# Two-layer patch model forward pass with token routing, attention and experts

A Trainium2 kernel in raw Bass, and a series of changes to it. Each change is traced through the code, then its result is given.

The kernel runs a batch of 32 images of 1025 tokens as a sequence of phases: embedding, norms, a gate, token selection, an MLP, a recurrence, attention, and a router with experts. Activations are kept mainly in SBUF in `H` and `XN`, with 64 features for each of two token halves on 128 partitions, and most phases loop over the images in pairs with two buffers `k`. Each engine has its own instruction stream inside an `nc.Block()`, and only counting semaphores order them; `sem_inc` calls give some counts a head start for buffers that begin free. In `attention_phase` each of the four compute engines walks the same list, `MAIN` or `TAIL`, of scores, weighted sums and delayed `"d"`, `"r"` and `"o"` entries that normalise and project each third of the tokens. The softmax reciprocal is the exponential of a negated logarithm, refined on GpSimd by a Newton step that uses the constant tile `two`.

## The inputs

The reference program's inputs, by name, type and shape:

~~~text
x: float32 [32, 1, 224, 224]
cls_tok: float32 [1, 1, 64]
L0_tok_W: float32 [64, 49]
L0_tok_b: float32 [64]
L0_tok_pos: float32 [1, 1024, 64]
L0_attn_wq: float32 [64, 64]
L0_attn_wk: float32 [64, 64]
L0_attn_wv: float32 [64, 64]
L0_attn_wa: float32 [64, 128]
L0_attn_wg: float32 [64, 64]
L0_attn_wo: float32 [64, 64]
L0_attn_gn_weight: float32 [64]
L0_attn_gn_bias: float32 [64]
L0_attn_bias: float32 [64]
L0_ffn_attention_mask: float32 [8, 1, 1, 1024]
L0_ffn_wr: float32 [64, 1]
L0_ffn_br: float32 [1]
L0_ffn_w1: float32 [64, 256]
L0_ffn_b1: float32 [256]
L0_ffn_w2: float32 [256, 64]
L0_ffn_b2: float32 [64]
L1_attn_W_ih: float32 [64, 64]
L1_attn_W_hh: float32 [64, 64]
L1_attn_b_ih: float32 [64]
L1_attn_b_hh: float32 [64]
L1_ffn_ln1_w: float32 [64]
L1_ffn_ln2_w: float32 [64]
L1_ffn_wq: float32 [64, 64]
L1_ffn_wk: float32 [32, 64]
L1_ffn_wv: float32 [32, 64]
L1_ffn_wo: float32 [64, 64]
L1_ffn_router_w: float32 [8, 64]
L1_ffn_w1: float32 [8, 170, 64]
L1_ffn_w2: float32 [8, 64, 170]
L1_ffn_w3: float32 [8, 170, 64]
~~~

## The kernel

This version passes the check below. Parts that the changes do not touch are left out, as marked.

~~~python
import numpy as np
import concourse.bass as bass
from concourse import mybir
from contextlib import ExitStack
F32 = mybir.dt.float32
BF16 = mybir.dt.bfloat16
ALU = mybir.AluOpType
ACT = mybir.ActivationFunctionType
AX = mybir.AxisListType
B = 32
D = 64
T = 1025
CH = 257
HP = 2 * CH
TP = 2 * HP
PD = 49
KSEL = 511
NH, NKV, HD = 4, 2, 16
TB, NTB = 114, 9
SB, NSB = 128, 8
TC, NTC = 342, 3
TQ = TC * NTC
NE, HID = 8, 170
NTL = -(-NE * HID // 128)
RB = 103
NEG = -1.0e30
LOWEST = -3.4028234663852886e38
HUGE = 3.0e38
TERMS = [(0, 0), (0, 1), (1, 0), (1, 1), (0, 2), (2, 0)]
NT = len(TERMS)
class Place:
# ... lines 32 to 35 left out
    def sb(self, ctx, name, shape, dt=F32):
        return ctx.enter_context(self.nc.sbuf_tensor(name, shape, dt))
    def ps(self, ctx, name, shape, dt=F32):
        return ctx.enter_context(self.nc.psum_tensor(name, shape, dt))
    def sem(self, name):
        self.used.append(self.sems.enter_context(self.nc.semaphore(name)))
        return self.used[-1]
# ... lines 43 to 46 left out
            def _(sp):
                for s in used:
                    sp.sem_clear(s)
# ... lines 50 to 70 left out
        def _(sp):
            for dst, src in dmas:
                sp.dma_start(dst, src).then_inc(ready, 16)
            sp.wait_ge(ready, 16 * len(dmas))
# ... lines 75 to 88 left out
            def _(sp):
                with sp.Fori(0, B // 2) as j:
                    for k in range(2):
                        i = 2 * j + k
                        sp.wait_ge(patch_free, i + 1)
                        sp.dma_start(patch[k][:], patches[:, i, :, :]).then_inc(patch_ready[k], 16)
            @block.tensor
            def _(pe):
                pe.sem_inc(patch_free, 2)
                with pe.Fori(0, B // 2) as j:
                    for k in range(2):
                        i = 2 * j + k
                        pe.wait_ge(patch_ready[k], 16 * j + 16)
                        pe.wait_ge(emb_free, i + 1)
                        last = mm2(nc, emb[k], wtok[:], patch[k])
                        last.then_inc(emb_ready, 1)
                        pe.wait_ge(emb_ready, i + 1)
                        pe.sem_inc(patch_free, 1)
# ... lines 107 to 120 left out
def norm_phase(nc, P, name, cst, src, dst, eps, centre, spill=None):
    with ExitStack() as c:
# ... lines 123 to 130 left out
        with nc.Block() as block:
            if spill is not None:
                @block.sync
                def _(sp):
                    sp.dma_start(spill, src[:].rearrange("p b c n -> p (b c n)")).then_inc(spilled, 16)
                    sp.wait_ge(spilled, 16)
            def staged(eng, first, second):
                first(0, 0)
                with eng.Fori(0, B // 2 - 1) as j:
                    for k in range(2):
                        first(2 * j + k + 1, 1 - k)
                        second(2 * j + k, k)
                first(B - 1, 1)
                second(B - 2, 0)
                second(B - 1, 1)
            @block.tensor
            def _(pe):
                def centre_it(i, k):
                    if centre:
                        pe.wait_ge(copied, i + 1)
                        mm2(nc, cen[k], cst["centre"], src[:, i, :, :]).then_inc(centred, 1)
                def variance(i, k):
                    pe.wait_ge(squared, i + 3)
                    pe.wait_ge(var_read, i + 1)
                    mm2(nc, var[k], cst["average"], sq[k]).then_inc(var_ready, 1)
                staged(pe, centre_it, variance)
            @block.scalar
            def _(act):
                def square(i, k):
                    if centre:
                        act.wait_ge(copied, i + 3)
                        nc.scalar.activation(sq[k][:], dst[:, i, :, :], ACT.Square).then_inc(squared, 1)
                def root(i, k):
                    act.wait_ge(var_ready, i + 1)
                    nc.scalar.activation(lg[k][:], var[k][:, :, 0:CH], ACT.Ln, bias=eps).then_inc(var_read, 1)
                    act.wait_ge(var_read, i + 3)
                    act.wait_ge(normed, i + 1)
                    nc.scalar.activation(rs[k][:], lg[k][:], ACT.Exp, scale=-0.5).then_inc(rstd_ready, 1)
                act.preload_act_table_set("natural_log_exp_and_others")
                act.sem_inc(var_read, 2)
                staged(act, square, root)
            @block.vector
            def _(dve):
                def take(i, k):
                    if centre:
                        dve.wait_ge(centred, i + 1)
                        nc.vector.tensor_copy(dst[:, i, :, :], cen[k][:, :, 0:CH]).then_inc(copied, 1)
                    else:
                        dve.wait_ge(normed, i + 1)
                        nc.vector.tensor_tensor(sq[k][:], src[:, i, :, :], src[:, i, :, :], ALU.mult)\
                            .then_inc(squared, 1)
                def scale(i, k):
                    dve.wait_ge(rstd_ready, i + 1)
                    left = (dst if centre else src)[:, i, :, :]
                    nc.vector.tensor_tensor(dst[:, i, :, :], left, rs[k][:], ALU.mult).then_inc(normed, 1)
                dve.sem_inc(normed, 2)
                dve.sem_inc(squared, 2)
                dve.sem_inc(copied, 2)
                staged(dve, take, scale)
def gate_phase(nc, P, A, H, XN):
    with ExitStack() as c:
        wg, wo = P.sb(c, "gate_wg", [128, 128]), P.sb(c, "gate_wo", [128, 128])
        gnb, ab = P.sb(c, "gate_gnb", [128, 1]), P.sb(c, "gate_ab", [128, 1])
        sl = [P.sb(c, f"gate_sl{k}", [128, 2, CH]) for k in range(2)]
        g = [P.ps(c, f"gate_g{k}", [128, 2, 512]) for k in range(2)]
        y = [P.ps(c, f"gate_y{k}", [128, 2, 512]) for k in range(2)]
        load_phase(nc, P, [(wg[:], A["wg"]), (wo[:], A["wo"]), (gnb[:], A["gnb"]), (ab[:], A["attn_b"])], "gate")
        wo_scaled, g_ready, silu_ready = (P.sem(f"gate_{x}") for x in ("wo_scaled", "g_ready", "silu_ready"))
        y_ready, y_added = P.sem("gate_y_ready"), P.sem("gate_y_added")
        with nc.Block() as block:
            @block.tensor
            def _(pe):
                pe.wait_ge(wo_scaled, 1)
                with pe.Fori(0, B // 2) as j:
                    for k in range(2):
                        i = 2 * j + k
                        pe.wait_ge(y_added, i + 1)
                        mm2(nc, g[k], wg[:], XN[:, i, :, :]).then_inc(g_ready, 1)
                    for k in range(2):
                        i = 2 * j + k
                        pe.wait_ge(silu_ready, i + 1)
                        mm2(nc, y[k], wo[:], sl[k]).then_inc(y_ready, 1)
            @block.scalar
            def _(act):
                act.preload_act_table_set("silu_and_others")
                with act.Fori(0, B // 2) as j:
                    for k in range(2):
                        i = 2 * j + k
                        act.wait_ge(g_ready, i + 1)
                        nc.scalar.activation(sl[k][:], g[k][:, :, 0:CH], ACT.Silu).then_inc(silu_ready, 1)
            @block.vector
            def _(dve):
                nc.vector.tensor_scalar(wo[:], wo[:], gnb[:, 0:1], None, ALU.mult).then_inc(wo_scaled, 1)
                dve.sem_inc(y_added, 2)
                with dve.Fori(0, B // 2) as j:
                    for k in range(2):
                        i = 2 * j + k
                        dve.wait_ge(y_ready, i + 1)
                        nc.vector.scalar_tensor_tensor(H[:, i, :, :], y[k][:, :, 0:CH], ab[:, 0:1], H[:, i, :, :],
                                                       ALU.add, ALU.add).then_inc(y_added, 1)
def token_weight_phase(nc, P, A, XN, wr_rows):
    with ExitStack() as c:
# ... lines 233 to 238 left out
        with nc.Block() as block:
            @block.tensor
            def _(pe):
                with pe.Fori(0, B // 2) as j:
                    for k in range(2):
                        i = 2 * j + k
                        pe.wait_ge(w_copied, i + 1)
                        mm2(nc, w[k], wr[:], XN[:, i, :, :]).then_inc(w_ready, 1)
            @block.scalar
            def _(act):
                act.sem_inc(w_copied, 2)
                for k in range(2):
                    act.sem_inc(stored[k], 32)
                with act.Fori(0, B // 2) as j:
                    for k in range(2):
                        i = 2 * j + k
                        act.wait_ge(w_ready, i + 1)
                        act.wait_ge(stored[k], 32 * j + 32)
                        nc.scalar.activation(row[k][:], w[k][:, :, 0:CH], ACT.Identity,
                                             bias=br[:, 0:1]).then_inc(w_copied, 1)
            @block.sync
            def _(sp):
                with sp.Fori(0, B // 2) as j:
                    for k in range(2):
                        i = 2 * j + k
                        sp.wait_ge(w_copied, i + 3)
                        for h in range(2):
                            sp.dma_start(wr_rows[bass.ds(i, 1), h, :],
                                         row[k][64 * h:64 * h + 1, :, :].rearrange("p c n -> p (c n)"))\
                                .then_inc(stored[k], 16)
                for k in range(2):
                    sp.wait_ge(stored[k], 32 * (B // 2) + 32)
def top_phase(nc, P, wr_rows, sel_rows):
    with ExitStack() as c:
# ... lines 273 to 277 left out
        with nc.Block() as block:
            @block.sync
            def _(sp):
                sp.dma_start(w[:], wr_rows.rearrange("b h n -> b (h n)")).then_inc(loaded, 16)
                sp.wait_ge(step, 2 + 128 + 3)
                sp.dma_start(sel_rows.rearrange("b h n -> b (h n)"), w[:]).then_inc(stored, 16)
                sp.wait_ge(stored, 16)
            @block.vector
            def _(dve):
# ... lines 287 to 299 left out
def mlp_phase(nc, P, A, H, XN, sel_rows):
    with ExitStack() as c:
# ... lines 302 to 312 left out
        with nc.Block() as block:
            @block.sync
            def _(sp):
                with sp.Fori(0, B // 2) as j:
                    for k in range(2):
                        i = 2 * j + k
                        sp.wait_ge(y_read, i + 1)
                        for h in range(2):
                            sp.dma_start(sel[k][64 * h:64 * h + 64, :, :].rearrange("p c n -> p (c n)"),
                                         sel_rows[bass.ds(i, 1), h, :].broadcast_to([64, HP]))\
                                .then_inc(sel_ready[k], 16)
# ... lines 324 to 339 left out
            def _(act):
                act.preload_act_table_set("gelu_apprx_tanh_and_others")
                act.sem_inc(gelu_ready, 2)
                with act.Fori(0, B // 2) as j:
                    for k in range(2):
                        i = 2 * j + k
                        for m in range(4):
                            act.wait_ge(u_ready, 4 * i + m + 1)
                            nc.scalar.activation(act_out[k][:, m, :, :], u[m % 2][:, :, 0:CH], ACT.Gelu_apprx_tanh,
                                                 bias=b1[:, m:m + 1]).then_inc(gelu_ready, 1)
            @block.gpsimd
            def _(pool):
                with pool.Fori(0, B // 2) as j:
                    for k in range(2):
                        i = 2 * j + k
                        nc.gpsimd.tensor_tensor(H[:, i, :, :], H[:, i, :, :], XN[:, i, :, :], op=ALU.add)\
                            .then_inc(r_ready, 1)
# ... lines 357 to 385 left out
            def _(pe):
                with pe.Fori(0, B // 2) as j:
                    for k in range(2):
                        i = 2 * j + k
                        for q in range(2):
                            nc.tensor.matmul(z[k][:, q, 0:CH], wih[:], XN[:, i, q, :], start=True, stop=False)
                        for q in range(2):
                            pe.wait_ge(tanh_done[q], i + 1)
                            nc.tensor.matmul(z[k][:, q, 0:CH], whh[:], hid[1 - k][:, q, :], start=False, stop=True)\
                                .then_inc(z_ready[q], 1)
            @block.scalar
            def _(act):
                act.preload_act_table_set("exp_and_others")
                act.wait_ge(bias_ready, 1)
                with act.Fori(0, B // 2) as j:
                    for k in range(2):
                        i = 2 * j + k
                        for q in range(2):
                            act.wait_ge(z_ready[q], i + 1)
                            act.wait_ge(added, i + 1)
                            nc.scalar.activation(hid[k][:, q, :], z[k][:, q, 0:CH], ACT.Tanh, bias=bih[:, 0:1])\
                                .then_inc(tanh_done[q], 1)
            @block.vector
            def _(dve):
                nc.vector.tensor_tensor(bih[:], bih[:], bhh[:], ALU.add).then_inc(bias_ready, 1)
                for q in range(2):
                    nc.vector.memset(hid[1][:, q, :], 0.0).then_inc(tanh_done[q], 1)
                dve.sem_inc(added, 2)
                with dve.Fori(0, B // 2) as j:
                    for k in range(2):
                        i = 2 * j + k
                        for q in range(2):
                            dve.wait_ge(tanh_done[q], i + 2)
                        nc.vector.tensor_tensor(H[:, i, :, :], H[:, i, :, :], hid[k][:], ALU.add).then_inc(added, 1)
def qkv_phase(nc, P, A, HN, cst, parts_d, va_d):
    NQK = (NH + NKV) * HD
    with ExitStack() as c:
# ... lines 423 to 443 left out
        with nc.Block() as block:
            @block.vector
            def _(dve):
# ... lines 447 to 454 left out
                def turn_parts(i, j, k):
                    for h in range(2):
                        for q in range(2):
                            s = slice(HP * h + CH * q, HP * h + CH * q + CH)
                            if q == 0:
                                dve.wait_ge(plain_ready, 2 * i + h + 1)
                                if h == 0:
                                    dve.wait_ge(p3_done, i + 1)
# ... lines 463 to 471 left out
                    dve.wait_ge(sin_done, 4 * i + 6)
                    nc.vector.tensor_tensor(qc[k][:], qc[k][:], qs[k][:], ALU.add).then_inc(sum_done, 1)
                def third_part(i, k):
                    dve.wait_ge(p2_done, i + 1)
                    nc.vector.tensor_tensor(part[k][:, 2, :], r1[k][:], part[k][:, 1, :],
                                            ALU.subtract).then_inc(p3_done, 1)
                def copy_v(i, j, k):
                    dve.wait_ge(v_turned, i + 1)
                    dve.wait_ge(stored[k], 64 * j + 64)
                    vv = vtp[k][:, 0:NSB * 32].rearrange("p (b g d) -> p b g d", b=NSB, g=NKV)
                    for r in range(2):
                        nc.vector.tensor_copy(va[k][:, 0:NSB, r:NH:2, 0:HD], vv)
                        last = nc.vector.tensor_copy(
                            va[k][0:4, NSB, r:NH:2, 0:HD],
                            vtp[k][0:4, NSB * 32:NTB * 32].rearrange("p (g d) -> p g d", g=NKV))
                    last.then_inc(va_done, 1)
                def image(i, j, k):
                    turn_parts(i, j, k)
                    third_part(i - 1, 1 - k)
                    copy_v(i, j, k)
# ... lines 492 to 499 left out
            def _(pe):
                pe.wait_ge(w_scaled, 1)
                with pe.Fori(0, B // 2) as j:
                    for k in range(2):
                        i = 2 * j + k
                        for h in range(2):
                            pe.wait_ge(cos_done, 2 * i + h + 1)
                            pe.wait_ge(v_copied, 2 * i + h + 1)
                            mm2(nc, plain[h], wq[:, h, 0, :], HN[:, i, :, :]).then_inc(plain_ready, 1)
                            for q in range(2):
                                pe.wait_ge(sin_done, 4 * i + 2 * h + q + 1)
                                nc.tensor.matmul(turned[q][0:NQK, 0:CH], wq[:, h, 1, 0:NQK], HN[:, i, q, :],
                                                 start=True, stop=True).then_inc(turned_ready, 1)
                        pe.wait_ge(v_copied, 2 * i + 4)
                        wait_alone(pe, va_done, i + 1, passed)
                        for b in range(NTB):
                            n = min(128, TP - 128 * b)
                            last = nc.tensor.transpose(vtp[k][0:n, 32 * b:32 * b + 32],
                                                       vt[k][96:128, 128 * b:128 * b + n],
                                                       cst["ident"][96:128, 96:128])
                        last.then_inc(v_turned, 1)
            @block.scalar
            def _(act):
                act.sem_inc(v_copied, 2)
                def copy_v(i, k):
                    for h in range(2):
                        act.wait_ge(plain_ready, 2 * i + h + 1)
                        act.wait_ge(va_done, i + 1)
                        nc.scalar.activation(
                            vt[k][96:128, HP * h:HP * h + HP].rearrange("p (c n) -> p c n", c=2),
                            plain[h][96:128, :, 0:CH], ACT.Copy).then_inc(v_copied, 1)
                def first_part(i, j, k):
                    act.wait_ge(sum_done, i + 1)
                    act.wait_ge(stored[k], 64 * j + 64)
                    nc.scalar.activation(part[k][:, 0, :], qc[k][:], ACT.Copy).then_inc(p1_done, 1)
                def second_part(i, k):
                    act.wait_ge(d1_done, i + 3)
                    nc.scalar.activation(part[k][:, 1, :], r1[k][:], ACT.Copy).then_inc(p2_done, 1)
                def image(i, j, k):
                    copy_v(i, k)
                    second_part(i - 1, 1 - k)
                    first_part(i, j, k)
                copy_v(0, 0)
                first_part(0, 0, 0)
                with act.Fori(0, B // 2 - 1) as j:
                    image(2 * j + 1, j, 1)
                    image(2 * j + 2, j + 1, 0)
                image(B - 1, B // 2 - 1, 1)
                second_part(B - 1, 1)
            @block.gpsimd
            def _(pool):
                pool.sem_inc(d1_done, 2)
                pool.sem_inc(p3_done, 2)
                with pool.Fori(0, B // 2) as j:
                    for k in range(2):
                        i = 2 * j + k
                        pool.wait_ge(p1_done, i + 1)
                        pool.wait_ge(p3_done, i + 1)
                        nc.gpsimd.tensor_tensor(r1[k][:], qc[k][:], part[k][:, 0, :], op=ALU.subtract)\
                            .then_inc(d1_done, 1)
            @block.sync
            def _(sp):
                for k in range(2):
                    sp.sem_inc(stored[k], 64)
                with sp.Fori(0, B // 2) as j:
                    for k in range(2):
                        i = 2 * j + k
                        sp.wait_ge(va_done, i + 3)
                        sp.dma_start(va_d[bass.ds(i, 1), :, :].rearrange("a p n -> (a p) n"),
                                     va[k][:].rearrange("p b h d -> p (b h d)")).then_inc(stored[k], 16)
                        for m, done in enumerate((p1_done, p2_done, p3_done)):
                            sp.wait_ge(done, i + (3 if m == 2 else 1))
                            sp.dma_start(parts_d[bass.ds(i, 1), m, :, :].rearrange("a p n -> (a p) n"),
                                         part[k][:, m, :]).then_inc(stored[k], 16)
                for k in range(2):
                    sp.wait_ge(stored[k], 64 * (B // 2) + 64)
def load_stacks(sp, parts_d, i, Q, K, arrived):
    for n, (a, b) in enumerate(TERMS):
# ... lines 578 to 583 left out
def attention_phase(nc, P, A, XN, H, parts_d, va_d, cst):
    NR = HD * NT + 2
    NMX = 2 * NH * NTB
    with ExitStack() as c:
        Q = [P.sb(c, f"aq{k}", [NR, NH, TP], BF16) for k in range(3)]
        K = [P.sb(c, f"ak{k}", [NR, NKV, TP], BF16) for k in range(3)]
# ... lines 590 to 598 left out
        nmT = [P.sb(c, f"nmT{k}", [NMX, TB], BF16) for k in range(2)]
        free = H[:].rearrange("p b c n -> p (b c n)")
        at = [0]
        def carve(n):
            at[0] += n
            return free[:, at[0] - n:at[0]]
        V = [carve(NTB * NH * 32).rearrange("p (b n) -> p b n", b=NTB) for _ in range(2)]
        prob = [carve(NH * TC).rearrange("p (h n) -> p h n", h=NH) for _ in range(3)]
        yv, rec, yn, lden = ([carve(TC) for _ in range(2)] for _ in range(4))
        ps = [P.ps(c, f"att_ps{n}", [128, 2, 512]) for n in range(2)]
        mp = [P.ps(c, f"att_mp{n}", [128, 512]) for n in range(2)]
        av = [P.ps(c, f"att_av{n}", [128, 512]) for n in range(2)]
        load_phase(nc, P, [(mask1f[:], A["mask1"]), (mask2f[:], A["mask2"]), (wo[:], A["attn_wo"]),
                           (sel[:], A["attn_sel"])], "att")
        set_up = P.sem("att_set_up")
        with nc.Block() as block:
            @block.vector
            def _(dve):
                nc.vector.memset(two[:], 2.0).then_inc(set_up, 1)
                for k in range(3):
                    nc.vector.memset(K[k][HD * NT:NR, :, :], 1.0).then_inc(set_up, 1)
                nc.vector.tensor_copy(mask1[:], mask1f[:]).then_inc(set_up, 1)
                nc.vector.tensor_copy(mask2[:], mask2f[:]).then_inc(set_up, 1)
        stacks_in = [P.sem(f"att_stacks_in{k}") for k in range(3)]
        rest_in = [P.sem(f"att_rest_in{k}") for k in range(2)]
        scored, expd, summed = P.sem("att_scored"), P.sem("att_exp"), P.sem("att_summed")
        mscored, reduced, joined = P.sem("att_mscored"), P.sem("att_reduced"), P.sem("att_joined")
        hi, lo, turned, nm_copied = (P.sem(f"att_{x}") for x in ("hi", "lo", "turned", "nm_copied"))
        y_copied, den_ready, rec_done, y_normed = (P.sem(f"att_{x}") for x in ("y_copied", "den_ready", "rec_done", "y_normed"))
        ln_done, rec_ready, newton = (P.sem(f"att_{x}") for x in ("ln_done", "rec_ready", "newton"))
        o_ready, o_added, passed = P.sem("att_o_ready"), P.sem("att_o_added"), P.sem("att_passed")
        units = []
        for t in range(NTB):
            n = 1 if t < 4 else 2 if t < 8 else 3
            w = TB * (t + 1) // n
            units += [(t, h, z, w * z, w) for h in range(NH) for z in range(n)]
        NU = len(units)
        pieces = [(q, s, max(SB * s, TC * q)) for q in range(NTC) for s in range(NSB + 1) if SB * s < TC * (q + 1)]
        NPC = len(pieces)
        NEX = 2 * NPC
        ends = [max(p for p in range(NPC) if pieces[p][0] == q) for q in range(NTC)]
        S_IN, R_IN = 16 * 2 * NT, 16 * (2 * NH + 1)
        FIRST_M, LAST_M = 1, NEX - 15
        def steps(last):
            out, m = [], 0
            for p in range(NPC):
                for u in (2 * p, 2 * p + 1):
                    out.append(("s", u))
                    while not last and m < NU and u >= FIRST_M + m * (LAST_M - FIRST_M) // NU:
                        out.append(("m", m))
                        m += 1
                    if not last and u == LAST_M:
                        out.append(("j", 0))
                    if not last and u == LAST_M + 2:
                        out.append(("t", 0))
                out.append(("w", p - 1))
                for q in range(NTC):
                    if p == ends[q - 1] + 2 if q else p == 1:
                        out.append(("d", q - 1))
                    if p == ends[q - 1] + 3 if q else p == 2:
                        out.append(("r", q - 1))
                    if p == ends[q - 1] + 5 if q else p == 4:
                        out.append(("o", q - 1))
            if last:
                out += [("w", NPC - 1), ("d", NTC - 1), ("r", NTC - 1), ("o", NTC - 1)]
            return out
        MAIN, TAIL = steps(False), steps(True)
        slots = {id(x): [e for e in x if e[0] in "sto"] for x in (MAIN, TAIL)}
        assert len(slots[id(MAIN)]) % 2 == 0 and NU % 2 == 0
        def keys(s):
            return SB if s < NSB else 1
        def every_image(run, before):
            before()
            run(0, 0, 0, 0, 0, MAIN, True)
            with run.eng.Fori(0, (B - 2) // 6) as j:
                for z in range(1, 7):
                    run(6 * j + z, z % 2, 3 * j + z // 2, z % 3, 2 * j + z // 3, MAIN, False)
            run(B - 1, (B - 1) % 2, (B - 1) // 2, (B - 1) % 3, (B - 1) // 3, TAIL, False)
        with nc.Block() as block:
            @block.sync
# ... lines 679 to 706 left out
            def _(pe):
# ... lines 708 to 723 left out
                def before():
# ... lines 725 to 727 left out
                    turn(ps[1], 0)
                def image(i, b, half, g, third, order, first):
                    mine = slots[id(order)]
                    def slot_free(n):
# ... lines 732 to 735 left out
                        elif kind == "o":
                            pe.wait_ge(o_added, NTC * (img + 1) + what + 1)
                        else:
                            pe.wait_ge(nm_copied, img + 2)
# ... lines 740 to 751 left out
                    def weigh(p):
# ... lines 753 to 756 left out
                        if s == 0:
                            pe.wait_ge(rec_done, NTC * i + q + 1)
                        wait_alone(pe, expd, NEX * (i + 1) + 2 * p + 2, passed)
                        for h in range(NH):
# ... lines 761 to 764 left out
                    def denominators(q):
                        x = (NTC * b + q) % 2
                        pe.wait_ge(y_copied, NTC * i + q + 1)
                        nc.tensor.matmul(av[x][:, 0:TC], sel[:], yv[x], start=True, stop=True).then_inc(den_ready, 1)
                    def project(slot, q):
                        x, t0 = (NTC * b + q) % 2, TC * (q % NTC)
                        pe.wait_ge(y_normed, NTC * i + q + 3)
                        for hf in range(2):
                            a, e = max(t0, HP * hf), min(t0 + TC, HP * hf + HP)
# ... lines 774 to 805 left out
            def _(act):
                act.preload_act_table_set("natural_log_exp_and_others")
                def image(i, b, half, g, third, order, first):
                    n = 0
                    for kind, u in order:
                        if kind == "d" and not (first and u < 0):
                            x = (NTC * b + u) % 2
                            act.wait_ge(den_ready, NTC * i + u + 1)
                            nc.scalar.activation(lden[x], av[x][:, 0:TC], ACT.Ln).then_inc(ln_done, 1)
                            act.wait_ge(ln_done, NTC * i + u + 1)
                            act.wait_ge(y_normed, NTC * i + u + 1)
                            nc.scalar.activation(rec[x], lden[x], ACT.Exp, scale=-1.0).then_inc(rec_ready, 1)
                        if kind == "s":
# ... lines 819 to 829 left out
            def _(dve):
# ... lines 831 to 855 left out
                def before():
# ... lines 857 to 862 left out
                    copy_turned(ps[1], 0, 0)
                def image(i, b, half, g, third, order, first):
                    n = 0
                    for kind, what in order:
# ... lines 867 to 876 left out
                        elif kind == "w" and what % NPC in ends:
                            q = pieces[what][0] if what >= 0 else -1
                            x = (NTC * b + q) % 2
                            dve.wait_ge(summed, NPC * i + what + 1 + 3)
                            dve.wait_ge(y_normed, NTC * i + q + 1)
                            nc.vector.tensor_copy(yv[x], av[x][:, 0:TC]).then_inc(y_copied, 1)
                        elif kind == "r":
                            x = (NTC * b + what) % 2
                            dve.wait_ge(rec_ready, NTC * i + what + 1)
                            nc.vector.tensor_tensor(lden[x], rec[x], av[x][:, 0:TC], ALU.mult).then_inc(rec_done, 1)
                        elif kind == "o":
                            dve.wait_ge(o_ready, NTC * i + what + 1)
                            img, t0 = (i if what >= 0 else i - 1), TC * (what % NTC)
                            flatx = XN[:, img, :, :].rearrange("p c n -> p (c n)")
                            for hf in range(2):
                                a, e = max(t0, HP * hf), min(t0 + TC, HP * hf + HP)
                                if a < e:
                                    r, cs = slice(64 * hf, 64 * hf + 64), slice(a - HP * hf, e - HP * hf)
                                    last = nc.vector.tensor_tensor(flatx[r, cs], flatx[r, cs],
                                                                   slot[r, 0, a - t0:e - t0], ALU.add)
                            last.then_inc(o_added, 1)
                image.eng = dve
                every_image(image, before)
                dve.wait_ge(o_added, NTC * B + NTC)
            @block.gpsimd
            def _(pool):
                def image(i, b, half, g, third, order, first):
                    for kind, q in order:
                        if kind == "r" and not (first and q < 0):
                            x = (NTC * b + q) % 2
                            pool.wait_ge(rec_done, NTC * i + q + 3)
                            nc.gpsimd.tensor_tensor(lden[x], two[:], lden[x], op=ALU.subtract).then_inc(newton, 1)
                            nc.gpsimd.tensor_tensor(rec[x], rec[x], yv[x], op=ALU.mult).then_inc(newton, 1)
                            pool.wait_ge(newton, 2 * (NTC * i + q) + 2)
                            nc.gpsimd.tensor_tensor(yn[x], rec[x], lden[x], op=ALU.mult).then_inc(y_normed, 1)
                image.eng = pool
                every_image(image, lambda: pool.sem_inc(y_normed, 2))
def router_phase(nc, P, A, FL, cst, we_d):
    E2 = 2 * NE
    NB_ = 5
    with ExitStack() as c:
        rw, ln2 = P.sb(c, "rw", [128, E2]), P.sb(c, "ln2r", [128, 1])
        lg = [P.sb(c, f"lg{k}", [E2, NB_ * RB]) for k in range(2)]
        LT = P.sb(c, "LT", [RB, B, NB_ * E2])
        load_phase(nc, P, [(rw[:], A["rw"]), (ln2[:], A["ln2"])], "router")
        w_scaled, lg_ready, lg_copied, turned, lt_copied = (P.sem(f"rt_{x}") for x in
                                                            ("w_scaled", "lg_ready", "lg_copied", "turned", "lt_copied"))
        passed = P.sem("rt_passed")
        with ExitStack() as cc:
            lp = [P.ps(cc, f"rt_lp{k}", [E2, 2, 512]) for k in range(2)]
            tp = [P.ps(cc, f"rt_tp{k}", [RB, 512]) for k in range(2)]
            with nc.Block() as block:
                @block.vector
                def _(dve):
                    nc.vector.tensor_scalar(rw[:], rw[:], ln2[:, 0:1], None, ALU.mult).then_inc(w_scaled, 1)
                    for k in range(2):
                        nc.vector.memset(lg[k][:, HP:NB_ * RB], 0.0).then_inc(lg_copied, 1)
                    dve.sem_inc(lt_copied, 2)
                    with dve.Fori(0, B // 2) as j:
                        for k in range(2):
                            i = 2 * j + k
                            dve.wait_ge(lg_ready, i + 1)
                            dve.wait_ge(lt_copied, i + 1)
                            nc.vector.tensor_copy(lg[k][:, 0:HP].rearrange("p (c n) -> p c n", c=2),
                                                  lp[k][:, :, 0:CH]).then_inc(lg_copied, 1)
# ... lines 942 to 958 left out
                def _(act):
                    with act.Fori(0, B // 2) as j:
                        for k in range(2):
                            i = 2 * j + k
                            act.wait_ge(turned, i + 1)
                            nc.scalar.activation(LT[:, i, :], tp[k][:, 0:NB_ * E2], ACT.Copy).then_inc(lt_copied, 1)
        NG = B * NB_ * 2
        with ExitStack() as cc:
# ... lines 967 to 974 left out
            def wide(x):
                return x[:].broadcast_to([RB, NG, NE])
# ... lines 977 to 979 left out
                def _(act):
                    act.preload_act_table_set("exp_and_others")
                    act.wait_ge(e_ready, 1)
                    nc.scalar.activation(pr, pr, ACT.Exp).then_inc(e_done, 1)
# ... lines 984 to 1013 left out
        with ExitStack() as cc:
            NRW = NB_ * E2
            WT = P.sb(cc, "WT", [NRW, B, RB])
# ... lines 1017 to 1022 left out
            with nc.Block() as block:
                @block.scalar
                def _(act):
                    with act.Fori(0, B // 2) as j:
                        for k in range(2):
                            i = 2 * j + k
                            act.wait_ge(copied, i + 1)
                            nc.scalar.activation(st[:, k, :], LT[:, i, :], ACT.Copy).then_inc(staged, 1)
                @block.tensor
                def _(pe):
                    with pe.Fori(0, B // 2) as j:
                        for k in range(2):
                            i = 2 * j + k
                            pe.wait_ge(staged, i + 1)
                            nc.tensor.transpose(wp[k][:], st[:, k, :], cst["ident"][0:RB, 0:RB]).then_inc(turned2, 1)
                @block.vector
                def _(dve):
                    dve.sem_inc(copied, 2)
                    with dve.Fori(0, B // 2) as j:
                        for k in range(2):
                            i = 2 * j + k
                            dve.wait_ge(turned2, i + 1)
                            nc.vector.tensor_copy(WT[:, i, :], wp[k][:]).then_inc(copied, 1)
                    dve.wait_ge(copied, B + 2)
                    cut(nc, cut_done, dve, WT[:], parts[:, 0], rest[:], parts[:, 1], parts[:, 2], 0)
                @block.sync
                def _(sp):
                    for a, n in ((0, 1), (1, 3), (2, 4)):
                        sp.wait_ge(cut_done, n)
                        for b in range(NB_):
                            sp.dma_start(we_d[a, :, :, RB * b:RB * b + RB], parts[E2 * b:E2 * b + E2, a, :, :])\
                                .then_inc(stored, 16)
                    sp.wait_ge(stored, 16 * 3 * NB_)
def expert_phase(nc, P, A, XN, FL, h4_d, we_d, out_d):
    with ExitStack() as c:
# ... lines 1058 to 1071 left out
                def _(dve):
                    nc.vector.tensor_copy(spread[:], spread32[:]).then_inc(spread_cast, 1)
                    for n in range(2):
                        nc.vector.tensor_scalar(raw[n][:], raw[n][:], ln2[:, 0:1], None, ALU.mult).then_inc(w_scaled, 1)
                    dve.wait_ge(w_scaled, 2)
                    n = 0
                    for w, r in zip(ws, raw):
                        n = cut(nc, w_cut, dve, r[:], w[:, 0, :], rest[:], w[:, 1, :], third[:], n)
                        nc.vector.tensor_copy(w[0:64, 2, :], third[0:64, :])
                        nc.vector.tensor_copy(w[64:128, 2, :], w[64:128, 0, :]).then_inc(w_cut, 1)
                        n += 1
                        dve.wait_ge(w_cut, n)
# ... lines 1084 to 1100 left out
        NLD = 16 * (8 + 6)
        NU = 2 * NTL
        with nc.Block() as block:
            @block.gpsimd
            def _(pool):
                for k in range(2):
                    pool.sem_inc(xs_ready[k], NLD)
                with pool.Fori(0, B // 2) as j:
                    for k in range(2):
                        i = 2 * j + k
                        f = [fl[k][:, m, :].rearrange("p (c n) -> p c n", c=2) for m in range(3)]
                        wait_alone(pool, xs_ready[k], NLD * j + NLD, passed)
                        nc.gpsimd.tensor_copy(f[0], FL[:, i, :, :]).then_inc(part_done, 1)
                        wait_alone(pool, part_done, 4 * i + 1, passed)
                        nc.gpsimd.tensor_tensor(fr[:], FL[:, i, :, :], f[0], op=ALU.subtract).then_inc(part_done, 1)
                        wait_alone(pool, part_done, 4 * i + 2, passed)
                        nc.gpsimd.tensor_copy(f[1], fr[:]).then_inc(part_done, 1)
                        wait_alone(pool, part_done, 4 * i + 3, passed)
                        nc.gpsimd.tensor_tensor(f[2], fr[:], f[1], op=ALU.subtract).then_inc(part_done, 1)
                        wait_alone(pool, part_done, 4 * i + 4, passed)
                        wait_alone(pool, h4_ready[k], 16 * j + 16, passed)
                        h4c = h4[k][:].rearrange("p (c n) -> p c n", c=2)
                        nc.gpsimd.tensor_tensor(h4c, XN[:, i, :, :], h4c, op=ALU.add).then_inc(r_ready, 1)
            @block.sync
            def _(sp):
                with sp.Fori(0, B // 2) as j:
                    for k in range(2):
                        i = 2 * j + k
                        sp.wait_ge(image_read, i + 1)
                        for a in range(3):
                            for h in range(2):
                                sp.dma_start(we[k][NE * a:NE * a + NE, HP * h:HP * h + HP],
                                             we_d[a, NE * h:NE * h + NE, i, 0:HP]).then_inc(xs_ready[k], 16)
                        sp.wait_ge(stored[k], 16 * j + 16)
                        sp.dma_start(h4[k][:], h4v[:, i, :]).then_inc(h4_ready[k], 16)
# ... lines 1136 to 1225 left out
def build(nc, A, out_d):
    with ExitStack() as ctx:
        P = Place(nc)
        H = P.sb(ctx, "H", [128, B, 2, CH])
        XN = P.sb(ctx, "XN", [128, B, 2, CH])
# ... lines 1231 to 1233 left out
        def dram(name, shape, dt=F32):
            return nc.dram_tensor(name, shape, dt, kind="Internal").ap()
# ... lines 1236 to 1244 left out
            def _(dve):
                nc.vector.tensor_copy(ident16[:], ident[:]).then_inc(ident_cast, 1)
# ... lines 1247 to 1283 left out
def layouts(x):
    f = {k: np.asarray(v) for k, v in x.items()}
    r = {}
    def col(v):
        return np.ascontiguousarray(np.tile(v.reshape(-1), 2)[:, None])
# ... lines 1289 to 1306 left out
    r["b1"] = np.tile(f["L0_ffn_b1"].reshape(4, D).T, (2, 1))
# ... lines 1308 to 1322 left out
    for name in ("w1", "w3"):
        w = np.zeros((NTL * 128, D), np.float32)
        w[0:NE * HID] = f[f"L1_ffn_{name}"].reshape(NE * HID, D)
        r[f"ex_{name}"] = np.tile(w.T, (2, 1))
# ... lines 1327 to 1330 left out
def tables():
# ... lines 1332 to 1339 left out
    r["cos"] = np.tile(np.cos(ang), (NH + NKV, 1)).astype(np.float32)
    r["sin"] = np.tile(np.sin(ang) * sign, (NH + NKV, 1)).astype(np.float32)
# ... lines 1342 to 1351 left out
    r["spread"] = np.tile(z, (3, 1))
    r["rank"] = np.tile(np.arange(NE, 0, -1, dtype=np.float32), (RB, 1))
    return r
def kernel(**inputs):
# ... lines 1356 to 1359 left out
    A = {n: nc.dram_tensor(f"in_{n}", a.shape, mybir.dt.from_np(a.dtype), kind="ExternalInput").ap()
         for n, a in arrays.items()}
    out_d = nc.dram_tensor("out_0", (128, B * HP), F32, kind="ExternalOutput").ap()
# ... lines 1363 to 1367 left out
~~~

## The check

Each version is built for the chip and then run in the instruction-level simulator with its race detector on. The run must end, and the outputs must be finite and agree with the reference within bounds. A version can fail by a data race (a PSUM bank conflict among them), a semaphore race, a deadlock, NaN or inf, wrong values, a read of memory that it has not written, or a refusal by the build. The simulator fills memory that was never written with NaN and refuses most reads of bytes that still belong to an earlier tile.

## Change 1, to the kernel above

~~~diff
--- before.py
+++ after.py
@@ -907,7 +907,7 @@
                             pool.wait_ge(rec_done, NTC * i + q + 3)
                             nc.gpsimd.tensor_tensor(lden[x], two[:], lden[x], op=ALU.subtract).then_inc(newton, 1)
                             nc.gpsimd.tensor_tensor(rec[x], rec[x], yv[x], op=ALU.mult).then_inc(newton, 1)
-                            pool.wait_ge(newton, 2 * (NTC * i + q) + 2)
+                            pool.wait_ge(newton, 2 * (NTC * i + q) + 4)
                             nc.gpsimd.tensor_tensor(yn[x], rec[x], lden[x], op=ALU.mult).then_inc(y_normed, 1)
                 image.eng = pool
                 every_image(image, lambda: pool.sem_inc(y_normed, 2))
~~~

The change raises the count that the GpSimd queue in `attention_phase` awaits on `newton` before it writes `yn[x]`, from `2 * (NTC * i + q) + 2` to `2 * (NTC * i + q) + 4`. Two things are to be checked: whether both operands `rec[x]` and `lden[x]` are complete when that multiply reads them, and whether the increments of `newton` issued before each wait reach the new count.

In GpSimd's `"r"` entry the subtract rewrites `lden[x]`, the next multiply rewrites `rec[x]`, and each ends in `.then_inc(newton, 1)`. Number the entries n = `NTC * i + q`. Once both writes of entry n have finished, these lines have added 2n + 2. A wait for 2n + 2 already proves both operands complete, and a larger count proves no less.

The first entry that runs is image 0 with q = 0, because `not (first and q < 0)` drops q = -1. Two increments stand in front of its wait, so `newton` reaches 2, while the wait asks for 4. The next two belong to entry n = 1, whose subtract and multiply sit behind this wait in the same GpSimd stream.

The wait therefore holds back the instructions that would satisfy it. `yn[x]` is not written, and `y_normed` stays at the 2 from `pool.sem_inc(y_normed, 2)`. TensorE's `pe.wait_ge(y_normed, NTC * i + q + 3)` needs 3 and stops as well: a deadlock.

Verdict: it deadlocks.

Result: the version deadlocked.

~~~text
DeadlockException: Deadlock detected!
simulate(): machine quiescent with 56 timeline(s) still parked — deadlock:
  core 0 I-11982: parked on SemWait { wait: SyncWait { sync_type: semaphore, id: 221, ant_name: Some("att_newton"), wait_mode: sem_ge_imm, wait_value: Some(4), wait_reg: None }, receive_overhead_ns: 35 }
  core 0 I-11984: parked on DeviceAcquire { device: Engine { engine: Pool, component: WAIT_STAGE }, role: OTHER, parts: DeviceParts { mask: 65535, mode: 0 } }
  core 0 I-11985: parked on DeviceAcquire { device: Engine { engine: Pool, component: WAIT_STAGE }, role: OTHER, parts: DeviceParts { mask: 65535, mode: 0 } }
  core 0 I-11987: parked on DeviceAcquire { device: Engine { engine: Pool, component: WAIT_STAGE }, role: OTHER, parts: DeviceParts { mask: 65535, mode: 0 } }
[cut]
~~~

## Change 2, to the kernel above

~~~diff
--- before.py
+++ after.py
@@ -657,7 +657,7 @@
                         out.append(("d", q - 1))
                     if p == ends[q - 1] + 3 if q else p == 2:
                         out.append(("r", q - 1))
-                    if p == ends[q - 1] + 5 if q else p == 4:
+                    if p == ends[q - 1] + 4 if q else p == 3:
                         out.append(("o", q - 1))
             if last:
                 out += [("w", NPC - 1), ("d", NTC - 1), ("r", NTC - 1), ("o", NTC - 1)]
~~~

The change places the `"o"` entries that `steps` emits inside its loop one piece earlier, directly after the piece that carries `"r"`. Two things are to be checked: whether the `y_normed` count that `project` awaits depends only on work each engine issues before its moved entry, and whether every `ps` slot in the reordered `slots` list is reused only after its previous reader finishes.

`pieces` has 3 + 6 + 9 = 18 entries and `ends` is [2, 8, 17]. In the loop `"d"` falls at p = 1, 4, 10, `"r"` at 2, 5, 11 and `"o"` now at 3, 6, 12. `project` awaits `NTC * i + q + 3`, the initial 2 of `y_normed` plus the units through its own. That unit comes from VectorE's copy at the earlier `"w"`, TensorE and ScalarE work at `"d"` and VectorE and GpSimd work at `"r"`. The four compute engines walk the same `order`, so each has issued its share before its own `"o"`. VectorE's `o_ready` wait likewise follows its `rec_done`, so no circle forms.

`MAIN` still has 36 + 1 + 3 = 40 slot entries and `TAIL` 36 + 4 = 40. In `MAIN` the `"o"` indices 10, 17, 31 become 8, 15, 29, keeping their parity, and `"t"` stays at 26. `slots` is rebuilt from the reordered list that `slot_free` consults. After an `"o"` it awaits `NTC * (img + 1) + what + 1`; VectorE's closing wait of 99 for 96 adds shows a head start of 3, so that count includes this very add. Scores and `"t"` keep their own order, so counts such as `nm_copied` at `img + 2` are unchanged.

Verdict: it passes the check.

Result: the version passed the check.

## Change 3, to the kernel above

~~~diff
--- before.py
+++ after.py
@@ -147,6 +147,7 @@
             def _(pe):
                 def centre_it(i, k):
                     if centre:
+                        pe.wait_ge(squared, i + 1)
                         pe.wait_ge(copied, i + 1)
                         mm2(nc, cen[k], cst["centre"], src[:, i, :, :]).then_inc(centred, 1)
                 def variance(i, k):
@@ -181,6 +182,8 @@
                             .then_inc(squared, 1)
                 def scale(i, k):
                     dve.wait_ge(rstd_ready, i + 1)
+                    if centre:
+                        dve.wait_ge(copied, i + 3)
                     left = (dst if centre else src)[:, i, :, :]
                     nc.vector.tensor_tensor(dst[:, i, :, :], left, rs[k][:], ALU.mult).then_inc(normed, 1)
                 dve.sem_inc(normed, 2)
@@ -907,7 +910,7 @@
                             pool.wait_ge(rec_done, NTC * i + q + 3)
                             nc.gpsimd.tensor_tensor(lden[x], two[:], lden[x], op=ALU.subtract).then_inc(newton, 1)
                             nc.gpsimd.tensor_tensor(rec[x], rec[x], yv[x], op=ALU.mult).then_inc(newton, 1)
-                            pool.wait_ge(newton, 2 * (NTC * i + q) + 2)
+                            pool.wait_ge(newton, 2 * (NTC * i + q) + 4)
                             nc.gpsimd.tensor_tensor(yn[x], rec[x], lden[x], op=ALU.mult).then_inc(y_normed, 1)
                 image.eng = pool
                 every_image(image, lambda: pool.sem_inc(y_normed, 2))
~~~

The change adds a `squared` wait to `centre_it` and a `copied` wait to `scale` in `norm_phase`, and raises the `newton` count awaited in `attention_phase` by two. Two things are to be checked: whether the added `squared` and `copied` counts are reached without work queued behind those waits, and whether `newton` reaches its new count from increments issued before each wait.

In `staged`, TensorE alternates `first(i + 1)` with `second(i)`, so from i = 2 on `centre_it(i)` stands behind `variance(i - 2)`. That call has already awaited `squared` at (i - 2) + 3 = i + 1, which is the count the new line asks for. For i = 0 and 1 the 2 from `dve.sem_inc(squared, 2)` is enough. In `scale(i)` the count i + 3 is the 2 from `dve.sem_inc(copied, 2)` plus the copies of images 0 to i, and VectorE issues `take(i)` ahead of `scale(i)`. Both added waits pass.

In `attention_phase` GpSimd raises `newton` twice per `"r"` entry, by the subtract and the first multiply. At image 0, q = 0 it has added 2 and now waits for 4. The next two increments belong to q = 1, behind this wait in the same stream, so they are never issued.

`y_normed` then stays at its initial 2. TensorE's `project` needs 3 and stops before raising `o_ready`, so VectorE stops at `dve.wait_ge(o_ready, NTC * i + what + 1)`. The kernel deadlocks.

Verdict: it deadlocks.

Result: the version deadlocked.

~~~text
DeadlockException: Deadlock detected!
simulate(): machine quiescent with 56 timeline(s) still parked — deadlock:
  core 0 I-10001: parked on SemWait { wait: SyncWait { sync_type: semaphore, id: 222, ant_name: Some("att_o_ready"), wait_mode: sem_ge_imm, wait_value: Some(1), wait_reg: None }, receive_overhead_ns: 7 }
  core 0 I-10003: parked on DeviceAcquire { device: Engine { engine: DVE, component: WAIT_STAGE }, role: OTHER, parts: DeviceParts { mask: 65535, mode: 0 } }
  core 0 I-10005: parked on DeviceAcquire { device: Engine { engine: DVE, component: WAIT_STAGE }, role: OTHER, parts: DeviceParts { mask: 65535, mode: 0 } }
  core 0 I-10007: parked on DeviceAcquire { device: Engine { engine: DVE, component: WAIT_STAGE }, role: OTHER, parts: DeviceParts { mask: 65535, mode: 0 } }
[cut]
~~~
